# A change to a kernel

A Trainium2 kernel in raw Bass. Each change is traced through the code before it is run; then its result is given, and at the end why.

## The inputs

From the reference program:

~~~python
kernel_name = 'mk_metaformer_d4_conv_nchw128_r4_93643e'
~~~

The reference program's inputs, by name, type and shape:

~~~text
x: float32 [8, 32, 16, 16]
L0_conv_Wq: float32 [32, 32]
L0_conv_bq: float32 [32]
L0_conv_Wk: float32 [32, 32]
L0_conv_bk: float32 [32]
L0_conv_Wv: float32 [32, 32]
L0_conv_bv: float32 [32]
L0_ffn_router_w: float32 [32, 8]
L0_ffn_router_b: float32 [8]
L0_ffn_expert_w: float32 [8, 32, 32]
L0_ffn_expert_b: float32 [8, 32]
L1_conv_W: float32 [32, 32, 3, 3]
L1_ffn_gate_w: float32 [16, 32]
L1_ffn_gate_b: float32 [16]
L1_ffn_weight1: float32 [16, 33, 128]
L1_ffn_weight2: float32 [16, 129, 32]
L2_conv_Wv: float32 [32, 32]
L2_conv_bv: float32 [32]
L2_conv_Wom: float32 [32, 108]
L2_conv_bom: float32 [108]
L2_conv_Wo: float32 [32, 32]
L2_conv_gamma: float32 [32]
L2_conv_beta: float32 [32]
L2_conv_Wc: float32 [32, 32]
L2_ffn_router_w: float32 [32, 8]
L2_ffn_router_b: float32 [8]
L2_ffn_expert_w: float32 [8, 32, 32]
L2_ffn_expert_b: float32 [8, 32]
L3_conv_Wk: float32 [32, 32]
L3_conv_bk: float32 [32]
L3_conv_Wq: float32 [32, 32]
L3_conv_bq: float32 [32]
L3_conv_Wv: float32 [32, 32]
L3_conv_bv: float32 [32]
L3_conv_Wu: float32 [32, 32]
L3_conv_bu: float32 [32]
L3_conv_pos_enc: float32 [4, 3969]
L3_ffn_gate_w: float32 [16, 32]
L3_ffn_gate_b: float32 [16]
L3_ffn_weight1: float32 [16, 33, 128]
L3_ffn_weight2: float32 [16, 129, 32]
~~~

## The kernel

This version passes the check below. Parts that the changes do not touch are left out, as marked.

~~~python
import concourse.bass as bass
from concourse import mybir
from contextlib import ExitStack
B, C, HH, WW = 8, 32, 16, 16
NPIX = HH * WW
P = 128
B4 = P // C
NBH = B // B4
NT = B * NPIX // P
F = NT * C
E8 = 8
E16, HID = 16, 128
HEADS, HC = 4, 8
# ... lines 14 to 21 left out
PRN = 3 * TRIO
# ... lines 23 to 26 left out
ROWS_AFTER = {(1, 1): (0, 1), (1, 2): (1, 2), (2, 0): (2, 3), (2, 1): (3, 4), (2, 2): (4, 6), (3, 0): (6, 7), (3, 1): (7, 8),
              (3, 2): (8, 9)}
HXN = K9 * NPIX
LXW = 96
BIG = 1e30
NEG = -3e38
# ... lines 33 to 48 stand in the diff
XRN = PADW * LINE
SLOT = B * NPIX
# ... lines 51 to 57 stand in the diff
    for g in range(8):
        taps = [(tap + g) % 9 for tap in range(9)]
        on_act, on_dve = taps[:ON_ACT1[g]], taps[ON_ACT1[g]:]
        act += [(g, (tap,)) for tap in on_act]
        paired = 2 * IN_PAIRS[g]
        two += [(g, tuple(on_dve[k:k + 2])) for k in range(0, paired, 2)]
# ... lines 64 to 83 left out
CST_SPEC = [("ident", 128), ("one", 1), ("eps6", 1), ("eps5", 1), ("zero", 1),
# ... lines 85 to 87 left out
CST, NCST = columns(CST_SPEC)
WA_SPEC = [("q0", 128), ("k0", 128), ("v0", 128), ("bq0", 1), ("bk0", 1), ("bv0", 32)]
WA, NWA = columns(WA_SPEC)
# ... lines 91 to 93 left out
WB, NWB = columns(WB_SPEC)
# ... lines 95 to 97 left out
WC, NWC = columns(WC_SPEC)
WD_SPEC = [("q1", 128), ("k1", 128), ("v1", 128), ("bq1", 1), ("bk1", 1), ("bv1", 32), ("u1", 128),
           ("bu1", 32), ("rel", 2 * HEADS * NPIX),
           ("gw1", 256), ("gb1", P), ("w11", E16 * HID), ("w21", E16 * C), ("b21", E16)]
WD, NWD = columns(WD_SPEC)
def metaformer(nc, x_in, cst_in, wa_in, wb_in, wc_in, wd_in, out):
    fp32 = mybir.dt.float32
    ALU, ACT, AX = mybir.AluOpType, mybir.ActivationFunctionType, mybir.AxisListType
    with ExitStack() as ctx:
# ... lines 107 to 111 left out
        def view(t, col, dims, p0=0, n=P):
            if isinstance(t, tuple):
                t, first = t
                col = first + col
            if isinstance(t, Bank):
                t, col = psum, t.at + col
            w = t.shape[1]
            return bass.AP(t, p0 * w + col, [[w, n]] + [list(d) for d in dims])
        sem = lambda name: ctx.enter_context(nc.semaphore(name))
        XT, XN, XNC, YC = sb("XT", F), sb("XN", F), sb("XNC", F), sb("YC", F)
        SQ = sb("SQ", F)
        XC = sb("XC", F)
        cst, wa, wb, wc, wd = sb("cst", NCST), sb("wa", NWA), sb("wb", max(NWB, 2 * PRN)), sb("wc", NWC), sb("wd", NWD)
        s16, mean, var, sd, rstd = (sb(n, NT) for n in ("s16", "mean", "var", "sd", "rstd"))
        QC, VT = sb("QC", HEADS * F), sb("VT", F)
        VZ = sb("VZ", F)
        mx, nm, rs, den, e0 = (sb(n, 64) for n in ("mx", "nm", "rs", "den", "e0"))
        bqh = sb("bqh", HEADS)
# ... lines 130 to 132 left out
        RINGS = sb("RINGS", 18 * F)
        PTS, SM, YG = (RINGS, 0), (RINGS, TURNED * 512), (RINGS, 2 * TURNED * 512)
        PR, EXB = (RINGS, 0), (RINGS, 8 * 512)
        SM3, VM = (RINGS, TURNED * 512), (RINGS, TURNED * 512 + 6 * 512)
# ... lines 137 to 141 left out
        HB, HT, PA = (QC, 0), (QC, F), (QC, 2 * F)
# ... lines 143 to 148 left out
        AM = sb("AM", B * 2 * KG)
        LXA = sb("LXA", B * 2 * LXW)
        VB = sb("VB", B * COLS)
        HX, LXT, XW = (RINGS, 0), (RINGS, 2 * HXN), (RINGS, 2 * HXN + 2 * NPIX)
        HY = sb("HY", B * 2 * HYN)
        PRD = sb("PRD", 2 * PRN)
# ... lines 155 to 161 stand in the diff
        ACT_RING = ((RINGS, 2 * SLOT), (RINGS, 3 * SLOT), (wd, SLOT))
        psum = ctx.enter_context(nc.psum_tensor("bank", [P, 8 * 512], fp32))
        class Bank:
            def __init__(self, i):
                self.at = 512 * i
            def __getitem__(self, key):
# ... lines 168 to 170 left out
        bank = [Bank(i) for i in range(8)]
# ... lines 172 to 178 left out
        def cv(name, n, c=0, p0=0, np_=P):
            return cst[p0:p0 + np_, CST[name] + c:CST[name] + c + n]
        ident = cv("ident", 128)
        head_s = sem("head_loaded")
        x_in_s, cst_s, wa_s, wb_s, wc_s, wd_s, out_s = (
            sem(n) for n in ("x_loaded", "cst_loaded", "wa_loaded", "wb_loaded", "wc_loaded", "wd_loaded", "stored"))
        dve_chain, pool_set, km_clear = sem("dve_chain"), sem("pool_set"), sem("km_clear")
        x_turned, xt_kept, bu_added = sem("x_turned"), sem("xt_kept"), sem("bu_added")
        centred, sq_made = sem("centred"), sem("sq_made")
        var_ready, sd_ready, xn_ready, xn_turned, xnc_ready = (
            sem(n) for n in ("var_ready", "sd_ready", "xn_ready", "xn_turned", "xnc_ready"))
        q_done, k_done, v_done, qc_ready, k0_ready, vt_ready, bqh_ready = (
            sem(n) for n in ("q_done", "k_done", "v_done", "qc_ready", "k0_ready", "vt_ready", "bqh_ready"))
        scored, nm_ready, p_ready, pt_done, pts_ready, pts_by_act, av_done = (
            sem(n) for n in ("scored", "nm_ready", "p_ready", "pt_done", "pts_ready", "pts_by_act", "av_done"))
        vz_clear, vz_ready = sem("vz_clear"), sem("vz_ready")
        yg_ready, yg_turned = sem("yg_ready"), sem("yg_turned")
        kc_ready, vm_ready, scored3, nm3_ready, p3_ready, pt3_done, pts3_dve, pts3_act = (
            sem(n) for n in ("kc_ready", "vm_ready", "scored3", "nm3_ready", "p3_ready", "pt3_done", "pts3_dve", "pts3_act"))
        av3_done, yv_ready, yv_turned = (sem(n) for n in ("av3_done", "yv_ready", "yv_turned"))
        pad_asked, pad_ready = sem("pad_asked"), sem("pad_ready")
        att_ready, att_turned, attc_ready, u_done = (
            sem(n) for n in ("att_ready", "att_turned", "attc_ready", "u_done"))
# ... lines 202 to 207 stand in the diff
            sem(n) for n in ("xr_act", "xr_dve", "xs_loaded", "linear_done", "squared", "l2_done", "d2_ready", "l2_ready",
                             "lo_ready", "lo_turned"))
        d_ready, d_used, a_ready, a_used = (
            sem(n) for n in ("d_ready", "d_used", "a_ready", "a_used"))
        ec_logits, ec_twice, ec_max, ec_exp, g_ready, g_turned, gt_ready, pooled, pa_ready = (
            sem(n) for n in ("ec_logits", "ec_twice", "ec_max", "ec_exp", "g_ready", "g_turned", "gt_ready", "pooled", "pa_ready"))
        h_done, h_ready, o_done, oc_ready, oc_turned, ob_ready, ec_out = (
            sem(n) for n in ("h_done", "h_ready", "o_done", "oc_ready", "oc_turned", "ob_ready", "ec_out"))
        base_ready, mm_ready = sem("base_ready"), sem("mm_ready")
        om_done, om_used, val_done, val_used, lxa_ready, xw_ready, lxa_clear = (
            sem(n) for n in ("om_done", "om_used", "val_done", "val_used", "lxa_ready", "xw_ready", "lxa_clear"))
        def pointed(turn, b):
            return 3 * turn + (1 if b == 0 else 2 if b < B4 else 3)
        t_done, lxt_ready, sel_done, abs_done, hat_ready, dy_ready, hy_abs, hy_apart, hy_ready, hym_ready, prod_done, prod_used = (
            sem(n) for n in ("t_done", "lxt_ready", "sel_done", "abs_done", "hat_ready", "dy_ready", "hy_abs", "hy_apart", "hy_ready",
                             "hym_ready", "prod_done", "prod_used"))
        paired, wo_done = sem("paired"), sem("wo_done")
        smp_ready, smp_turned, sc_ready, mean_done, mean_ready, sum_ready, sum_done, cen_ready, sq_ready, sq_done, bn_ready, dc_ready = (
            sem(n) for n in ("smp_ready", "smp_turned", "sc_ready", "mean_done", "mean_ready", "sum_ready", "sum_done", "cen_ready",
                             "sq_ready", "sq_done", "bn_ready", "dc_ready"))
        bnv_ready, bsd_ready, yc_ready, wc_done = (sem(n) for n in ("bnv_ready", "bsd_ready", "yc_ready", "wc_done"))
        fin_turned, fin_dve, fin_act = sem("fin_turned"), sem("fin_dve"), sem("fin_act")
        block = ctx.enter_context(nc.Block())
        def turned(n, bh):
            return NBH * n + (NBH if n > 2 else 0) + bh + 1
# ... lines 233 to 246 left out
        def _(sp):
# ... lines 248 to 250 left out
            sp.dma_start(cst[:, HEAD:], cst_in[:, HEAD:]).then_inc(cst_s, 16)
# ... lines 252 to 260 left out
            sp.dma_start(wd[:, :], wd_in).then_inc(wd_s, 16)
# ... lines 262 to 267 left out
        def _(pool):
            def ones_row(turn):
                pool.memset(view(PA, 0, [[1, F]], n=C), 0.0).then_inc(pa_set, 1)
                pool.wait_ge(pa_set, 2 * turn + 1)
                pool.memset(view(PA, 0, [[1, F]], C, 1), 1.0).then_inc(pa_set, 1)
# ... lines 273 to 319 left out
                    pairs(turn, b, 0)
                    if b + 1 < B:
                        masked(turn, b + 1)
                    pairs(turn, b, 1)
                    last(turn, b, 0)
                    last(turn, b, 1)
# ... lines 326 to 331 stand in the diff
        def _(act):
            tables = [0]
            def table(func):
                act.activation(spare[:, tables[0]:tables[0] + 1], cv("one", 1), func)
                tables[0] += 1
            def deviations_apart(n, eps, between=None):
                table(ACT.Sqrt)
                for bh in range(NBH):
                    act.wait_ge(centred, NBH * n + bh + 1)
                    act.activation(SQ[:, bh * NPIX:(bh + 1) * NPIX], XN[:, bh * NPIX:(bh + 1) * NPIX],
                                   ACT.Square).then_inc(sq_made, 1)
                    bk, at = NORM_SRC[n][bh]
                    kept = act.activation(XT[:, bh * NPIX:(bh + 1) * NPIX], bk[:, at:at + NPIX], ACT.Copy)
                    if bh:
                        kept.then_inc(xt_kept, 1)
                    act.wait_ge(var_ready, NBH * n + bh + 1)
                    act.activation(sd[:, 8 * bh:8 * bh + 8], var[:, 8 * bh:8 * bh + 8], ACT.Sqrt, scale=1.0 / C,
                                   bias=cv(eps, 1)).then_inc(sd_ready, 1)
                    if bh == 0 and between is not None:
                        between()
            def deviations(n, eps):
                table(ACT.Sqrt)
                for bh in range(NBH):
                    act.wait_ge(centred, NBH * n + bh + 1)
                    act.activation(SQ[:, bh * NPIX:(bh + 1) * NPIX], XN[:, bh * NPIX:(bh + 1) * NPIX],
                                   ACT.Square).then_inc(sq_made, 1)
                for bh in range(NBH):
                    act.wait_ge(var_ready, NBH * n + bh + 1)
                    act.activation(sd[:, 8 * bh:8 * bh + 8], var[:, 8 * bh:8 * bh + 8], ACT.Sqrt, scale=1.0 / C,
                                   bias=cv(eps, 1)).then_inc(sd_ready, 1)
                if NORM_SRC[n] is not None:
                    for bh in range(NBH):
                        bk, at = NORM_SRC[n][bh]
                        ins = act.activation(XT[:, bh * NPIX:(bh + 1) * NPIX], bk[:, at:at + NPIX], ACT.Copy)
                    ins.then_inc(xt_kept, 1)
            def norm(n, eps, then=None):
                deviations(n, eps)
                for bh in range(NBH):
                    act.wait_ge(xn_turned, turned(n, bh))
                    act.activation(XNC[:, bh * NPIX:(bh + 1) * NPIX], bank[NORM_BANKS[n][bh]][:, 0:NPIX],
                                   ACT.Copy).then_inc(xnc_ready, 1)
                if then is not None:
                    table(then)
            def queries0(bh):
                act.wait_ge(q_done, bh + 1)
                act.activation(QC[:, bh * NPIX:(bh + 1) * NPIX], (bank[1], bank[6])[bh][:, 0:NPIX], ACT.Identity,
                               bias=wa[:, WA["bq0"]:WA["bq0"] + 1]).then_inc(qc_ready, 1)
            def attend():
                for s in range(B):
                    if s == 1:
                        queries0(1)
                    if s == B4:
                        act.wait_ge(vz_clear, 1)
                        act.wait_ge(vt_ready, 1)
                        for j in range(2):
                            mine, other = (view(t, at * B4 * C, [[2 * B4 * C, 2], [1, B4 * C]], 64 * j, 64)
                                           for t, at in ((VZ, j), (VT, 1 - j)))
                            act.activation(mine, other, ACT.Copy).then_inc(vz_ready, 1)
                        act.wait_ge(pt_done, TURNED_BY_ACT + 1)
                        act.activation(view(PTS, TURNED_BY_ACT * 512, [[1, 3 * P]]),
                                       turned_bank[TURNED_BY_ACT % 3][:, 0:3 * P], ACT.Copy).then_inc(pts_by_act, 1)
                    act.wait_ge(nm_ready, s + 1)
                    for j in range(2):
                        u, at = 2 * s + j, s * 512 + j * NEAR
                        ins = act.activation(view(SM, at, [[1, NEAR]]), view(SM, at, [[1, NEAR]]), ACT.Exp, scale=-1.0,
                                             bias=nm[:, u:u + 1], accum_out=rs[:, u:u + 1])
                    ins.then_inc(p_ready, 1)
                for bh in range(NBH):
                    if bh:
                        act.wait_ge(pad_asked, 1)
                        act.activation(e0[:, 0:NT], den[:, 0:NT], ACT.Exp).then_inc(pad_ready, 1)
                    act.wait_ge(av_done, bh + 1)
                    act.activation(view(YG, bh * NPIX, [[1, NPIX]]), values_bank[bh][:, 0:NPIX], ACT.Copy).then_inc(yg_ready, 1)
            def top2(turn):
                def keep(s):
                    act.wait_ge(expert_done, turn * 8 + s + 1)
                    act.activation(view(EXB, s * 512, [[1, 512]]), bank[2 + s][:, :], ACT.Copy).then_inc(expert_kept, 1)
                keep(0)
                act.wait_ge(gate_ready, turn + 1)
                act.activation(EX[:, :], LG[:, :], ACT.Exp).then_inc(ex_ready, 1)
# ... lines 412 to 414 left out
                act.activation(GT[:, 0:P], bank[1][:, 0:P], ACT.Copy).then_inc(gwt_ready, 1)
            def expert_choice(turn):
                act.wait_ge(ec_max, turn + 1)
                act.wait_ge(ec_twice, turn + 1)
                act.activation(PB[:, :], bank[3][:, 0:NPIX], ACT.Exp, bias=nm[:, 0:1], accum_out=rs[:, 0:1]).then_inc(ec_exp, 1)
                table(ACT.Gelu)
                act.wait_ge(g_turned, turn + 1)
                act.activation(GT[:, :], bank[2][:, 0:NPIX], ACT.Copy).then_inc(gt_ready, 1)
                act.wait_ge(pooled, turn + 1)
                act.wait_ge(pa_set, 2 * turn + 1)
                act.activation(view(PA, 0, [[1, B], [C, E16]], n=C), view(bank[3], 0, [[E16, B], [1, E16]], n=C),
                               ACT.Copy).then_inc(pa_ready, 1)
                act.wait_ge(h_done, turn + 1)
                act.activation(view(HB, 0, [[1, F]]), bank[4][:, :], ACT.Gelu).then_inc(h_ready, 1)
                act.wait_ge(h_turned, turn + 1)
                act.activation(view(HT, 0, [[1, F]]), bank[0][:, :], ACT.Copy).then_inc(ht_ready, 1)
            act.dma_start(cst[:, 0:HEAD], cst_in[:, 0:HEAD]).then_inc(head_s, 16)
            act.wait_ge(head_s, 16)
            norm(0, "eps6", then=ACT.Exp)
            act.wait_ge(wa_s, 16)
            act.wait_ge(cst_s, 16)
            queries0(0)
# ... lines 437 to 443 stand in the diff
                g, (tap,) = ACT_JOBS[k]
                out, x = every(ACT_RING[k % len(ACT_RING)], tap) if bh is None else every_other(ACT_RING[k % len(ACT_RING)], tap, bh)
                return act.activation(out, x, ACT.Abs, scale=-1.0, bias=view(wb, WB["lw"] + 9 * g + tap, [[1, 1]]))
            for bh in range(NBH):
                act.wait_ge(xn_turned, NBH * 2 + 2 * bh + 1)
                spread_out(lambda o, i: act.activation(o, i, ACT.Copy), bh, 0).then_inc(xr_act, 1)
# ... lines 450 to 466 left out
            def points_out(i):
                act.wait_ge(t_done, i + 1)
                after(act, sel_done, 9 * (i - 1))
                act.activation(view(LXT, i % 2 * NPIX, [[1, NPIX]], n=LXW), bank[7][0:LXW, 0:NPIX],
                               ACT.Copy).then_inc(lxt_ready, 1)
            def rows_apart(turn, rows):
                act.wait_ge(lxa_ready, pointed(turn, B4))
                for r in range(*rows):
                    ins = act.activation(view(HY, B4 * 2 * HYN + r, [[HYN, 2 * B4], [NR, 3], [3 * NR, 3 * G]]),
                                         view(LY, B4 * 2 * KG, [[KG, 2 * B4], [3 * G, 3], [1, 3 * G]]), ACT.Abs, scale=-1.0,
                                         bias=cv("yg", 1, r))
                ins.then_inc(hy_apart, 1)
            def rows_hat(i):
# ... lines 480 to 487 left out
                act.activation(hy, hy, ACT.Relu, scale=-1.0, bias=cv("one", 1)).then_inc(hy_ready, 1)
            def hats(i, t):
# ... lines 490 to 493 left out
                act.activation(view(HX, hx, [[NPIX, 3], [1, NPIX]]), view(bank[4], 0, [[512, 3], [1, NPIX]]), ACT.Abs,
                               bias=cv("mx", 1)).then_inc(abs_done, 1)
                act.wait_ge(abs_done, 3 * i + t + 1)
                act.activation(view(HX, hx, [[1, 3 * NPIX]]), view(HX, hx, [[1, 3 * NPIX]]), ACT.Relu, scale=-1.0,
                               bias=cv("one", 1)).then_inc(hat_ready, 1)
            def deform(turn, src, src_ready, counts):
                after(act, val_done, NBH * turn)
                for bh in range(NBH):
                    act.wait_ge(src_ready, counts[bh])
                    act.activation(view(XW, bh * NR * NA * WW, [[NA * WW, NR], [WW, NA], [1, WW]]),
                                   view(src, bh * NPIX, [[WW, NR], [7 * WW, NA], [1, WW]]), ACT.Copy).then_inc(xw_ready, 1)
                act.wait_ge(lxa_ready, pointed(turn, 0))
                act.activation(view(MM, 0, [[KG, 2], [1, KG]]), view(bank[4], 2 * KG, [[3 * KG, 2], [1, KG]]),
                               ACT.Copy).then_inc(mm_ready, 1)
                for b in range(B):
                    i = B * turn + b
                    if b == 0:
                        points_out(i)
                        act.wait_ge(lxa_ready, pointed(turn, 1))
                        act.activation(view(MM, 2 * KG, [[KG, 2], [2 * KG, B4 - 1], [1, KG]]),
                                       view(bank[0], 2 * KG, [[512, 2], [3 * KG, B4 - 1], [1, KG]]), ACT.Copy).then_inc(mm_ready, 1)
# ... lines 515 to 525 left out
                for bh in range(NBH):
                    act.wait_ge(smp_turned, NBH * turn + bh + 1)
                    act.activation(YC[:, bh * NPIX:(bh + 1) * NPIX], bank[7 - bh][:, 0:NPIX], ACT.Copy).then_inc(sc_ready, 1)
                act.wait_ge(mean_ready, turn + 1)
                for bh in range(NBH):
# ... lines 531 to 533 left out
                    act.activation(D2[:, bh * NPIX:(bh + 1) * NPIX], bank[4 - 4 * bh][:, 0:NPIX], ACT.Square, bias=c1[:, 0:1],
                                   accum_out=c2[:, 3 * bh:3 * bh + 1]).then_inc(sq_ready, 1)
                table(ACT.Sqrt)
# ... lines 537 to 539 left out
                if turn == 0:
                    for bh in range(NBH):
                        act.activation(YC[:, bh * NPIX:(bh + 1) * NPIX], ACC[:, bh * NPIX:(bh + 1) * NPIX], ACT.Relu,
                                       scale=c1[:, 2:3], bias=wc[:, WC["beta"]:WC["beta"] + 1]).then_inc(dc_ready, 1)
            act.wait_ge(wc_s, 16)
            deform(0, XNC, xnc_ready, (7, 8))
# ... lines 546 to 557 stand in the diff
                    u, at = 2 * s + j, s % 6 * 512 + j * 256
# ... lines 559 to 566 stand in the diff
                after(act, av3_done, gr - 1)
                act.activation(view(PTS, s % TURNED * 512, [[1, 512]]), turned3_bank[s % 3][:, :], ACT.Copy).then_inc(pts3_act, 1)
# ... lines 569 to 576 stand in the diff
                        act.wait_ge(av3_done, 4)
                        act.activation(view(YV, 0, [[1, NPIX]]), values3_bank[:, 0:NPIX], ACT.Copy).then_inc(yv_ready, 1)
            weights(GROUPS3 - 1)
            act.wait_ge(av3_done, 8)
            act.activation(view(YV, NPIX, [[1, NPIX]]), values3_bank[:, NPIX:F], ACT.Copy).then_inc(yv_ready, 1)
            act.wait_ge(att_turned, 1)
            act.activation(YC[:, :], bank[1][:, :], ACT.Copy).then_inc(attc_ready, 1)
            norm(7, "eps5", then=ACT.Exp)
            expert_choice(1)
            act.wait_ge(fin_turned, NBH)
            act.activation(XC[:, NPIX:F], bank[6][:, 0:NPIX], ACT.Copy).then_inc(fin_act, 1)
        @block.vector
        def _(dve):
# ... lines 590 to 594 left out
            def tiles(t, col=0):
                return view(t, col, [[C, NT], [1, C]])
            def per_tile(t):
                return view(t, 0, [[1, NT], [0, C]])
            def norm(n, sums=None, first=0, step=1, meanwhile=None):
                half = NT // 2
                of = lambda t, bh: view(t, bh * NPIX, [[C, half], [1, C]])
                x = lambda bh: of(XT, bh) if sums is None else view(*NORM_SRC[n][bh], [[C, half], [1, C]])
                per_tile = lambda t, bh: view(t, bh * half, [[1, half], [0, C]])
                one = lambda t, bh: t[:, bh * half:(bh + 1) * half]
                if n in APART:
                    for bh in range(NBH):
                        dve.wait_ge(sums, first + step * bh)
                        link(dve.tensor_reduce(one(s16, bh), x(bh), AX.X, ALU.add))
                        dve.scalar_tensor_tensor(of(XN, bh), per_tile(s16, bh), -1.0 / C, x(bh), ALU.mult, ALU.add).then_inc(centred, 1)
                        dve.wait_ge(sq_made, NBH * n + bh + 1)
                        dve.tensor_reduce(one(var, bh), of(SQ, bh), AX.X, ALU.add).then_inc(var_ready, 1)
                        if bh and meanwhile is not None:
                            meanwhile()
                        dve.wait_ge(sd_ready, NBH * n + bh + 1)
                        link(dve.reciprocal(one(rstd, bh), one(sd, bh)))
                        dve.tensor_tensor(of(XN, bh), of(XN, bh), per_tile(rstd, bh), ALU.mult).then_inc(xn_ready, 1)
                    dve.wait_ge(xn_ready, NBH * (n + 1))
                    return
                for bh in range(NBH):
                    if sums is not None:
                        dve.wait_ge(sums, first + step * bh)
                    ins = dve.tensor_reduce(one(s16, bh), x(bh), AX.X, ALU.add)
                    links[0] += 1
                    ins.then_inc(dve_chain, 1)
                for bh in range(NBH):
                    dve.wait_ge(dve_chain, links[0] - 1 + bh)
                    dve.scalar_tensor_tensor(of(XN, bh), per_tile(s16, bh), -1.0 / C, x(bh), ALU.mult,
                                             ALU.add).then_inc(centred, 1)
                for bh in range(NBH):
                    dve.wait_ge(sq_made, NBH * n + bh + 1)
                    dve.tensor_reduce(one(var, bh), of(SQ, bh), AX.X, ALU.add).then_inc(var_ready, 1)
                for bh in range(NBH):
                    dve.wait_ge(sd_ready, NBH * n + bh + 1)
                    link(dve.reciprocal(one(rstd, bh), one(sd, bh)))
                    dve.tensor_tensor(of(XN, bh), of(XN, bh), per_tile(rstd, bh), ALU.mult).then_inc(xn_ready, 1)
                dve.wait_ge(xn_ready, NBH * (n + 1))
# ... lines 637 to 663 left out
            def top2(turn):
                by_e = lambda t: view(t, 0, [[E8, NT], [1, E8]])
                one = lambda t: view(t, 0, [[1, NT], [0, E8]])
                keys = view(cst, CST["keys"], [[0, NT], [1, E8]])
# ... lines 668 to 824 left out
            def values(turn, bh):
# ... lines 826 to 828 left out
            def sample(i, t, half):
# ... lines 830 to 833 left out
                dve.tensor_tensor(view(prd(i, half), t * TRIO, [[3 * COLS, GP], [6 * NR, CG], [1, 6 * NR]]),
                                  view(bank[q % 2 * 2], 0, [[512, GP], [6 * NR, CG], [1, 6 * NR]]),
                                  view(HY, (i % B * 2 + half) * HYN + t * 3 * G * NR, [[6 * NR, GP], [0, CG], [1, 6 * NR]]),
                                  ALU.mult).then_inc(prod_used, 1)
# ... lines 838 to 861 left out
            def deform(turn):
# ... lines 863 to 885 left out
                dve.tensor_scalar(c1[:, 0:1], bank[3][:, 0:1], -1.0, None, ALU.mult).then_inc(mean_ready, 1)
# ... lines 887 to 898 left out
                dve.tensor_tensor(c1[:, 2:3], c1[:, 3:4], wc[:, WC["gamma"]:WC["gamma"] + 1], ALU.mult).then_inc(bn_ready, 1)
                dve.wait_ge(bn_ready, turn + 1)
            deform(0)
            deform(1)
            for bh in range(NBH):
                half = lambda t: t[:, bh * NPIX:(bh + 1) * NPIX]
                link(dve.tensor_scalar(half(ACC), half(ACC), c1[:, 2:3], wc[:, WC["beta"]:WC["beta"] + 1], ALU.mult, ALU.add))
# ... lines 906 to 924 stand in the diff
                after(dve, pt3_done, s - 5)
                for j in range(2):
                    u, at = 2 * s + j, s % 6 * 512 + j * 256
                    ins = dve.tensor_tensor_reduce(view(SM3, at, [[1, 256]]), scores3_bank[i][:, j * 256:j * 256 + 256],
                                                   view(wd, WD["rel"] + (j * HEADS + h) * NPIX, [[1, NPIX]]),
# ... lines 930 to 932 left out
                dve.wait_ge(pt3_done, s + 1)
                after(dve, av3_done, s // 4 - 1)
                dve.tensor_copy(view(PTS, s % TURNED * 512, [[1, 512]]), turned3_bank[s % 3][:, :]).then_inc(pts3_dve, 1)
            for gr in range(GROUPS3):
                for i in range(4):
# ... lines 938 to 944 stand in the diff
            link(dve.reciprocal(den[:, :], rs[:, :]))
            dve.wait_ge(yv_turned, 1)
            for bh in range(NBH):
                for j in range(2):
                    at = (2 * bh + j) * P
                    ins = dve.tensor_tensor(view(Y2, at, [[C, B4], [HC, HEADS], [1, HC]]),
                                            view(bank[0], at, [[C, B4], [HC, HEADS], [1, HC]]),
                                            view(den, 32 * bh + j, [[2, B4], [8, HEADS], [0, HC]]), ALU.mult)
            ins.then_inc(att_ready, 1)
            norm(7, u_done, 1, 0)
            expert_choice(1, wd, {"b2": WD["b21"]})
# ... lines 956 to 958 left out
        def _(pe):
# ... lines 960 to 963 left out
            def keep_warm(bk, count):
                for _ in range(count):
                    pe.matmul(bk[:, 0:P], ident, ident, start=True, stop=True)
            def residual(bk, col, x0, n):
                pe.matmul(bk[:, col:col + n], ident, XT[:, x0:x0 + n], start=True, stop=False, skip_group_check=True)
            def norm(n):
                keep_warm(bank[NORM_BANKS[n][1]], FILL[n])
                for bh in range(NBH):
                    pe.wait_ge(xn_ready, NBH * n + bh + 1)
                    for half in range(2):
                        g = 2 * bh + half
                        ins = pe.transpose(bank[NORM_BANKS[n][bh]][:, half * P:(half + 1) * P],
                                           XN[:, g * P:(g + 1) * P], ident)
                    ins.then_inc(xn_turned, 1)
            def w_(t, at, n=P, p0=0, np_=P):
                return t[p0:p0 + np_, at:at + n]
            def project(t, at, banks, spare_bank):
                pe.wait_ge(xnc_ready, 12)
                pe.matmul(banks[0][:, :], w_(t, at["k"]), XNC[:, :], start=True, stop=True).then_inc(k_done, 1)
                pe.matmul(banks[1][:, :], w_(t, at["q"]), XNC[:, :], start=True, stop=True).then_inc(q_done, 1)
                for g in range(4):
                    ins = pe.matmul(banks[2][:, g * P:(g + 1) * P], XNC[:, g * P:(g + 1) * P], w_(t, at["v"]),
                                    start=True, stop=True)
                ins.then_inc(v_done, 1)
                keep_warm(spare_bank, FILL_KEYS)
            def attend():
                def scores(bh):
                    pe.wait_ge(k0_ready, bh + 1)
                    pe.wait_ge(qc_ready, bh + 1)
# ... lines 993 to 1015 left out
                def values(bh):
# ... lines 1017 to 1050 left out
            def top2(turn, w, at, nx):
                ones = view(cst, CST["one"], [[0, P]], n=1)
                pe.matmul(bank[1][:, 0:P], ones, view(w, at["rb"], [[0, NT], [1, E8]], n=1), start=True, stop=False,
                          skip_group_check=True)
# ... lines 1055 to 1079 left out
                for bh in range(NBH):
                    pe.matmul(moe_out[bh][0][:, 0:NPIX], GT[:, 0:P], w_(w, at["eb"] + bh * NPIX, NPIX), start=False, stop=False,
                              skip_group_check=True)
# ... lines 1083 to 1098 left out
            def expert_choice(turn, w, at, nx):
                for bk, done in ((bank[1], ec_logits), (bank[3], ec_twice)):
                    for bh in range(NBH):
                        pe.wait_ge(xnc_ready, 2 * nx - 1 + bh)
# ... lines 1103 to 1105 left out
                if turn:
                    pe.wait_ge(xt_kept, 7)
# ... lines 1108 to 1110 left out
                else:
                    pe.wait_ge(xt_kept, 3)
# ... lines 1113 to 1130 left out
                for e in range(E16):
                    q, j = divmod(e, 4)
                    ins = pe.matmul(bank[4][C * j:C * (j + 1), q * HID:(q + 1) * HID], view(PA, e * C, [[1, C]], n=C + 1),
                                    w[0:C + 1, at["w1"] + e * HID:at["w1"] + (e + 1) * HID], start=True, stop=True,
                                    skip_group_check=True)
# ... lines 1136 to 1149 left out
                pe.transpose(bank[1][:, 0:C], OC[:, :], cst[0:C, CST["ident"]:CST["ident"] + C]).then_inc(oc_turned, 1)
                keep_warm(bank[5], FILL_HOP)
                pe.wait_ge(ob_ready, turn + 1)
                if turn:
                    for bh in range(NBH):
                        pe.matmul(bank[(7, 6)[bh]][:, 0:NPIX], OB[:, bh * P:(bh + 1) * P], GX[:, :], start=False, stop=True,
                                  skip_group_check=True).then_inc(fin_turned, 1)
                else:
                    for g in range(4):
                        bh, half = divmod(g, 2)
                        ins = pe.matmul(bank[7][:, g * P:(g + 1) * P], GX[:, half * P:(half + 1) * P],
                                        OB[:, bh * P:(bh + 1) * P], start=False, stop=True, skip_group_check=True)
# ... lines 1162 to 1165 left out
            norm(0)
            pe.wait_ge(cst_s, 16)
            pe.wait_ge(wa_s, 16)
            attend()
            pe.wait_ge(yg_ready, 2)
            for g in range(4):
                ins = pe.transpose(bank[4][:, g * P:(g + 1) * P], view(YG, g * P, [[1, P]]), ident)
            ins.then_inc(yg_turned, 1)
# ... lines 1174 to 1181 stand in the diff
                        for half in range(2):
                            t = 8 * bh + 4 * half + 2 * pair + j
                            for copy in range(4):
                                ins = pe.matmul(view(bank[(0, 1, 3, 4)[2 * bh + pair]], j * NPIX + half * P, [[1, P]],
                                                     C * copy, C), XN[:, t * C:(t + 1) * C], ident, start=True, stop=True,
                                                skip_group_check=True)
                    ins.then_inc(xn_turned, 1)
            keep_warm(bank[5], FILL_SPREAD)
            two_images = lambda slot, j: view(slot, 2 * j * WW, [[B * WW, HH], [1, 2 * WW]])
            def sum_over(weights, ky, j, bk, **flags):
                return pe.matmul(bk[32 * j:32 * j + 32, :], weights,
                                 view(XS, xr_at(3 * ky, 2 * j), [[LINE, HH], [PADW, 2], [1, WW]], n=3 * C), skip_group_check=True, **flags)
# ... lines 1194 to 1220 left out
            pe.wait_ge(xt_kept, 2)
# ... lines 1222 to 1233 left out
            def based():
                pe.wait_ge(base_ready, 1)
                pe.matmul(bank[4][:, 0:6 * KG], ident, base[:, :], start=True, stop=False, skip_group_check=True)
                for half in range(2):
                    pe.matmul(bank[half][:, 0:9 * KG], ident, view(base, half * 3 * KG, [[0, 3], [1, 3 * KG]]), start=True, stop=False,
                              skip_group_check=True)
# ... lines 1240 to 1274 left out
            def deform(turn, src):
                def offsets(bk, at, b, count, half):
                    g = 2 * (b // B4) + half
                    pe.matmul(bk[:, at:at + count * 3 * KG], src[:, g * P:(g + 1) * P],
                              w_(wc, WC["om"] + b % B4 * 3 * KG, count * 3 * KG), start=(b == B4), stop=True,
                              skip_group_check=True).then_inc(om_done, 1)
                def values(bh, first, end):
# ... lines 1282 to 1299 left out
                pe.wait_ge(*((dc_ready, 2) if turn else (xnc_ready, 8)))
# ... lines 1301 to 1340 left out
                pe.matmul(bank[3][:, 0:1], w_(wc, WC["wo4"]), c1[:, 1:2], start=True, stop=True).then_inc(mean_done, 1)
                mixed(1)
                keep_warm(bank[5], FILL_BN[0])
                for bh in range(NBH):
                    pe.wait_ge(sq_ready, NBH * turn + bh + 1)
                    ins = pe.matmul(bank[2][:, 0:1], cv("avg", P), c2[:, 3 * bh:3 * bh + 1], start=(bh == 0), stop=bool(bh),
                                    skip_group_check=True)
# ... lines 1348 to 1351 left out
                else:
                    keep_warm(bank[5], FILL_BN[1])
            pe.wait_ge(xnc_ready, 7)
            deform(0, XNC)
# ... lines 1356 to 1358 left out
            pe.wait_ge(xt_kept, 4)
            for bh in range(NBH):
                residual(halves_out[bh][0], 0, bh * NPIX, NPIX)
            for bh in range(NBH):
                pe.wait_ge(yc_ready, bh + 1)
                for half in range(2):
                    g = 2 * bh + half
                    ins = pe.matmul(halves_out[bh][0][:, half * P:(half + 1) * P], YC[:, g * P:(g + 1) * P], w_(wc, WC["wc"]),
                                    start=False, stop=True, skip_group_check=True)
# ... lines 1368 to 1382 stand in the diff
                            after(pe, nm3_ready, 4 * (gr - 1) + i + 1)
                        ins = pe.matmul(scores3_bank[i][:, j * 256:j * 256 + 256],
                                        view(QC, h * F + bh * NPIX + j * P, [[1, P]], 32 * i, 32),
                                        view(KC, bh * NPIX, [[1, NPIX]], 32 * i, 32), start=True, stop=True)
                        if j:
                            ins.then_inc(scored3, 1)
# ... lines 1389 to 1395 stand in the diff
                    if i == ON_ACT:
                        pe.wait_ge(pts3_act, gr + 1)
                    else:
                        pe.wait_ge(pts3_dve, 3 * gr + i + 1 - (i > ON_ACT))
                for j in range(2):
                    for kt in range(2):
                        ins = pe.transpose(turned3_bank[s % 3][:, (2 * kt + j) * P:(2 * kt + j + 1) * P],
                                           view(SM3, s % 6 * 512 + (2 * j + kt) * P, [[1, P]]), ident)
                ins.then_inc(pt3_done, 1)
            def values3(gr):
                bh, h = divmod(gr, HEADS)
# ... lines 1407 to 1413 stand in the diff
                    for i in range(4):
                        s = 4 * gr + i
                        ins = pe.matmul(values3_bank[32 * i:32 * i + 32, bh * NPIX:(bh + 1) * NPIX],
                                        view(VM, h * F + ((2 * bh + kt) * B4 + i) * C, [[1, C]]),
                                        view(PTS, s % TURNED * 512 + kt * NPIX, [[1, NPIX]]),
# ... lines 1419 to 1429 stand in the diff
                turn3(4 * gr + 2)
                if gr:
                    values3(gr - 1)
                turn3(4 * gr + 3)
            keep_warm(bank[3], FILL_DRAIN)
            values3(GROUPS3 - 1)
            pe.wait_ge(bu_added, 1)
            residual(bank[2], 0, 0, F)
            pe.wait_ge(yv_ready, 2)
            for g in range(4):
                ins = pe.transpose(bank[0][:, g * P:(g + 1) * P], view(YV, g * P, [[1, P]]), ident)
            ins.then_inc(yv_turned, 1)
            keep_warm(bank[3], FILL_DRAIN)
# ... lines 1443 to 1461 left out
    for half in range(2):
# ... lines 1463 to 1493 left out
    put("keys", np.tile(E8 - np.arange(E8), (P, 1)))
    put("dtaps", on_dve[p % C // 4])
    return c
def _layouts(np, a):
# ... lines 1498 to 1556 left out
    for half in range(2):
# ... lines 1558 to 1561 left out
    wd = pack(WD, NWD, {"q1": blocks(a["L3_conv_Wq"].T), "k1": blocks(a["L3_conv_Wk"].T),
# ... lines 1563 to 1580 left out
~~~

## The check

Each version is built for the chip and then run in the instruction-level simulator with its race detector on. The run must end, and the outputs must be finite and agree with the reference within bounds. A version can fail by a data race, a semaphore race, a deadlock, NaN or inf, wrong values, a read of memory that it has not written, or a refusal by the build. The simulator fills memory that was never written with NaN and refuses most reads of bytes that still belong to an earlier tile. The race detector takes semaphore waits and drains, with what follows from them, as order. Queue order serves between TensorE's matmuls and transposes, except in the row-tile case below; on another engine it does not order a compute instruction's write after an earlier compute instruction's read, whatever the distance. It also counts as data races, when nothing orders them, two engines on one PSUM bank and 32-partition quadrant, reads included; two matmuls from different row tiles of one tiling mode into one bank and quadrant; and two Pool instructions in which different Q7 cores both read or both write the same 16 partitions, the cores being counted from each operand's start partition. A wait on an engine's compute instruction covers its earlier compute instructions. Most reads of SBUF or PSUM bytes last written under another tensor's name are refused, padding included.

## Change 1, to the kernel above

~~~diff
--- before.py
+++ after.py
@@ -33,16 +33,16 @@
 TURNED = 8
 NEAR = 12 * WW
 TURNED_BY_ACT = 2
-NORM_BANKS = ((0, 7), (0, 3), (0, 1), (0, 5), (5, 3), (0, 5), (0, 1), (0, 5))
+NORM_BANKS = ((0, 7), (0, 3), (0, 1), (0, 5), (5, 3), (0, 5), (0, 6), (0, 5))
 FAR = 2.0 ** 100
-APART = (2,)
+APART = (6,)
 FILL_BN = (6, 6)
 FILL_LAST = 1
 FILL_TAIL, FILL_HATS = 12, 2
-FILL_KEYS = 3
+FILL_KEYS, FILL_FIRST, FILL_QUERIES = 3, 1, 2
 FILL_GATES, FILL_PAIR = 4, 2
 FILL, FILL_EC = (13, 18, 12, 6, 5, 9, 12, 8), 2
-FILL_HOP, FILL_PROB, FILL_DRAIN = 2, 8, 3
+FILL_HOP, FILL_PROB, FILL_DRAIN = 2, 4, 3
 GROUPS3 = 8
 ON_ACT = 2
 LINE = B * PADW
@@ -51,7 +51,7 @@
 ON_ACT1 = (4, 4, 4, 4, 4, 4, 3, 3)
 IN_PAIRS = (2, 1, 1, 1, 1, 1, 1, 1)
 ONE, TWO, ABS, SQUARE_TIME, D2_TIME = 12, 37, 20, 23, 11
-FILL_SPREAD, FILL_APART = 6, (1, 3)
+FILL_SPREAD = 6
 LINEAR_AT, SQUARE_AT, NORM_AT, D2_AT = 8, 11, 36, 27
 def distance_jobs():
     act, one, two = [], [], []
@@ -155,7 +155,7 @@
         SMT = sb("SMT", F)
         def prd(i, half):
             return (wb if i % 2 else PRD, half * PRN)
-        KC, YV = (PRD, 0), (PRD, F)
+        KC, YV, QS = (PRD, 0), (PRD, F), (PRD, 2 * F)
         K0 = (YC, 0)
         XR, XS = (PRD, 0), (PRD, XRN)
         DVE_RING = ((RINGS, 0), (RINGS, SLOT), (wd, 0))
@@ -202,6 +202,7 @@
         routed, gate_ready, ex_ready, expert_done, expert_kept, weighed = (
             sem(n) for n in ("routed", "gate_ready", "ex_ready", "expert_done", "expert_kept", "weighed"))
         halved, last_halved, mixed_done = sem("halved"), sem("last_halved"), sem("mixed_done")
+        qs_ready, heads_ready = sem("qs_ready"), sem("heads_ready")
         pa_set, h_turned, ht_ready = sem("pa_set"), sem("h_turned"), sem("ht_ready")
         gw_ready, gw_turned, gwt_ready = (sem(n) for n in ("gw_ready", "gw_turned", "gwt_ready"))
         xr_act, xr_dve, xs_loaded, linear_done, squared, l2_done, d2_ready, l2_ready, lo_ready, lo_turned = (
@@ -326,6 +327,15 @@
             pool.wait_ge(prod_done, 2 * B * 6)
             pool.memset(view(VM, 0, [[1, HEADS * F]]), 0.0).then_inc(km_clear, 1)
             top2(1)
+            pool.wait_ge(wd_s, 16)
+            for gr in range(1, GROUPS3):
+                bh, h = divmod(gr, HEADS)
+                pool.wait_ge(qs_ready, bh + 1)
+                pool.tensor_tensor(QC[:, h * F + bh * NPIX:h * F + (bh + 1) * NPIX], view(QS, bh * NPIX, [[1, NPIX]]),
+                                   view(cst, CST["hm"] + h, [[0, NPIX]]), ALU.mult).then_inc(heads_ready, 1)
+            pool.wait_ge(xt_kept, 6)
+            pool.tensor_tensor(view(XT, 0, [[C, NT], [1, C]]), view(XT, 0, [[C, NT], [1, C]]), view(wd, WD["bu1"], [[0, NT], [1, C]]),
+                               ALU.add).then_inc(bu_added, 1)
             pool.wait_ge(scored3, 4 * GROUPS3)
             ones_row(1)
         @block.scalar
@@ -437,7 +447,7 @@
             attend()
             norm(1, "eps5", then=ACT.Exp)
             top2(0)
-            deviations_apart(2, "eps6")
+            deviations(2, "eps6")
             act.wait_ge(wb_s, 16)
             act.wait_ge(pool_set, 1)
             def distance(k, bh=None):
@@ -546,12 +556,17 @@
             deform(1, YC, dc_ready, (1, 2))
             norm(5, "eps5", then=ACT.Exp)
             top2(1)
-            norm(6, "eps6", then=ACT.Exp)
+            def first_half():
+                act.wait_ge(xn_turned, turned(6, 0))
+                act.activation(XNC[:, 0:NPIX], bank[NORM_BANKS[6][0]][:, 0:NPIX], ACT.Copy).then_inc(xnc_ready, 1)
+            deviations_apart(6, "eps6", first_half)
+            act.wait_ge(wd_s, 16)
+            act.wait_ge(bqh_ready, 1)
             act.wait_ge(q_done, 3)
-            act.wait_ge(bqh_ready, 1)
-            def heads(h):
-                act.activation(QC[:, h * F:(h + 1) * F], bank[7][:, :], ACT.Identity, scale=cv("hm", 1, h),
-                               bias=bqh[:, h:h + 1]).then_inc(qc_ready, 1)
+            act.activation(QC[:, 0:NPIX], bank[4][:, 0:NPIX], ACT.Identity, scale=cv("hm", 1, 0), bias=bqh[:, 0:1]).then_inc(qc_ready, 1)
+            act.activation(view(QS, 0, [[1, NPIX]]), bank[4][:, 0:NPIX], ACT.Identity,
+                           bias=wd[:, WD["bq1"]:WD["bq1"] + 1]).then_inc(qs_ready, 1)
+            table(ACT.Exp)
             def probabilities(s):
                 act.wait_ge(nm3_ready, s + 1)
                 for j in range(2):
@@ -559,8 +574,6 @@
                     ins = act.activation(view(SM3, at, [[1, 256]]), view(SM3, at, [[1, 256]]), ACT.Exp, scale=-1.0,
                                          bias=nm[:, u:u + 1], accum_out=rs[:, u:u + 1])
                 ins.then_inc(p3_ready, 1)
-            for h in range(3):
-                heads(h)
             def weights(gr):
                 s = 4 * gr + ON_ACT
                 act.wait_ge(pt3_done, s + 1)
@@ -569,8 +582,6 @@
             for gr in range(GROUPS3):
                 for i in range(4):
                     probabilities(4 * gr + i)
-                    if gr == 0 and i == 0:
-                        heads(3)
                     if gr and i == 0:
                         weights(gr - 1)
                     if gr == 5 and i == 0:
@@ -906,19 +917,27 @@
                 dve.tensor_tensor(half(YC), half(ACC), half(XNC), ALU.add).then_inc(yc_ready, 1)
             norm(5, wc_done, 1)
             top2(1)
-            norm(6, mixed_done, 3)
             dve.wait_ge(wd_s, 16)
             dve.tensor_scalar(bqh[:, :], cv("hm", HEADS), wd[:, WD["bq1"]:WD["bq1"] + 1], None, ALU.mult)\
                .then_inc(bqh_ready, 1)
-            dve.wait_ge(k_done, 3)
-            dve.tensor_scalar(view(KC, 0, [[1, F]]), bank[6][:, :], wd[:, WD["bk1"]:WD["bk1"] + 1], None, ALU.add).then_inc(kc_ready, 1)
-            dve.wait_ge(v_done, 2)
-            dve.wait_ge(km_clear, 1)
-            by_head = lambda t, o, step: view(t, o, [[HC, HEADS], [step, NT], [1, HC]])
-            dve.tensor_tensor(view(VM, 0, [[F + HC, HEADS], [C, NT], [1, HC]]), by_head(bank[5], 0, C),
-                              by_head(wd, WD["bv1"], 0), ALU.add).then_inc(vm_ready, 1)
-            dve.wait_ge(xt_kept, 6)
-            dve.tensor_tensor(tiles(XT), tiles(XT), view(wd, WD["bu1"], [[0, NT], [1, C]]), ALU.add).then_inc(bu_added, 1)
+            def keys3(bh):
+                dve.wait_ge(k_done, 3 + bh)
+                dve.tensor_scalar(view(KC, bh * NPIX, [[1, NPIX]]), bank[(1, 6)[bh]][:, 0:NPIX], wd[:, WD["bk1"]:WD["bk1"] + 1], None,
+                                  ALU.add).then_inc(kc_ready, 1)
+            def values_by_head(bh):
+                by_head = lambda t, o, step: view(t, o, [[HC, HEADS], [step, NT // 2], [1, HC]])
+                dve.wait_ge(v_done, 2 + bh)
+                dve.wait_ge(km_clear, 1)
+                dve.tensor_tensor(view(VM, bh * NPIX, [[F + HC, HEADS], [C, NT // 2], [1, HC]]), by_head(bank[(5, 7)[bh]], bh * NPIX, C),
+                                  by_head(wd, WD["bv1"], 0), ALU.add).then_inc(vm_ready, 1)
+            def second_half():
+                keys3(1)
+                dve.wait_ge(q_done, 4)
+                dve.tensor_scalar(view(QS, NPIX, [[1, NPIX]]), bank[6][:, NPIX:F], wd[:, WD["bq1"]:WD["bq1"] + 1], None,
+                                  ALU.add).then_inc(qs_ready, 1)
+                values_by_head(1)
+            norm(6, mixed_done, 3, meanwhile=lambda: keys3(0))
+            values_by_head(0)
             def extremes(s):
                 h, i = s // 4 % HEADS, s % 4
                 dve.wait_ge(scored3, s + 1)
@@ -938,7 +957,12 @@
                     extremes(4 * gr + i)
                     if gr and i % 2:
                         weights(4 * gr - 4 + i)
+                if gr == 0:
+                    dve.wait_ge(xn_turned, turned(6, 1))
+                    dve.tensor_copy(XNC[:, NPIX:F], bank[NORM_BANKS[6][1]][:, 0:NPIX]).then_inc(xnc_ready, 1)
                 weights(4 * gr)
+                if gr == 0:
+                    second_half()
             weights(4 * GROUPS3 - 3)
             weights(4 * GROUPS3 - 1)
             dve.wait_ge(p3_ready, 4 * GROUPS3)
@@ -1174,8 +1198,8 @@
             norm(1)
             pe.wait_ge(wb_s, 16)
             top2(0, wb, {"r": WB["r0"], "rb": WB["rb0"], "eb": WB["eb0"], "ew": WB["ew0"]}, 2)
+            keep_warm(bank[NORM_BANKS[2][1]], FILL[2])
             for bh in range(NBH):
-                keep_warm(bank[NORM_BANKS[2][1]] if bh == 0 else bank[5], FILL_APART[bh])
                 pe.wait_ge(xn_ready, NBH * 2 + bh + 1)
                 for pair in range(2):
                     for j in range(2):
@@ -1368,15 +1392,35 @@
                 ins.then_inc(wc_done, 1)
             norm(5)
             top2(1, wc, {"r": WC["r1"], "rb": WC["rb1"], "eb": WC["eb1"], "ew": WC["ew1"]}, 5)
-            norm(6)
+            def turn_half(bh):
+                pe.wait_ge(xn_ready, NBH * 6 + bh + 1)
+                for half in range(2):
+                    g = 2 * bh + half
+                    ins = pe.transpose(bank[NORM_BANKS[6][bh]][:, half * P:(half + 1) * P], XN[:, g * P:(g + 1) * P], ident)
+                ins.then_inc(xn_turned, 1)
+            def project3(bh, keys, queries, values):
+                mine = XNC[:, bh * NPIX:(bh + 1) * NPIX]
+                pe.wait_ge(xnc_ready, 11 + bh)
+                pe.matmul(keys, w_(wd, WD["k1"]), mine, start=True, stop=True, skip_group_check=True).then_inc(k_done, 1)
+                pe.matmul(queries, w_(wd, WD["q1"]), mine, start=True, stop=True, skip_group_check=True).then_inc(q_done, 1)
+                for half in range(2):
+                    g = 2 * bh + half
+                    ins = pe.matmul(values[:, half * P:(half + 1) * P], XNC[:, g * P:(g + 1) * P], w_(wd, WD["v1"]), start=True,
+                                    stop=True, skip_group_check=True)
+                ins.then_inc(v_done, 1)
+            keep_warm(bank[0], FILL_FIRST)
+            turn_half(0)
+            keep_warm(bank[5], FILL_QUERIES)
             pe.wait_ge(wd_s, 16)
-            project(wd, {"q": WD["q1"], "k": WD["k1"], "v": WD["v1"]}, (bank[6], bank[7], bank[5]), bank[4])
+            project3(0, bank[1][:, 0:NPIX], bank[4][:, 0:NPIX], bank[5][:, 0:NPIX])
             def scores3(gr):
                 bh, h = divmod(gr, HEADS)
-                if bh == 0:
-                    pe.wait_ge(qc_ready, 2 + h + 1)
-                if gr == 0:
-                    pe.wait_ge(kc_ready, 1)
+                if gr:
+                    pe.wait_ge(heads_ready, gr)
+                else:
+                    pe.wait_ge(qc_ready, 3)
+                if h == 0:
+                    pe.wait_ge(kc_ready, bh + 1)
                 for j in range(2):
                     for i in range(4):
                         if j == 0:
@@ -1389,7 +1433,12 @@
             def turn3(s):
                 pe.wait_ge(p3_ready, s + 1)
                 if s == 0:
+                    pe.wait_ge(qs_ready, 1)
+                if s == 1:
                     pe.wait_ge(vm_ready, 1)
+                if s == 2:
+                    pe.wait_ge(kc_ready, 2)
+                    pe.wait_ge(qs_ready, 2)
                 if s >= 3:
                     copied = s - 3
                     gr, i = divmod(copied, 4)
@@ -1407,7 +1456,7 @@
                 pe.wait_ge(pts3_act, gr + 1)
                 pe.wait_ge(pts3_dve, 3 * gr + 3)
                 if gr == 0:
-                    pe.wait_ge(qc_ready, 2 + HEADS)
+                    pe.wait_ge(vm_ready, 2)
                 if gr == HEADS:
                     pe.wait_ge(yv_ready, 1)
                 for kt in range(2):
@@ -1419,11 +1468,13 @@
                                         start=(h == 0 and kt == 0), stop=(h == HEADS - 1 and kt == 1), skip_group_check=True)
                 ins.then_inc(av3_done, 1)
             scores3(0)
-            keep_warm(bank[4], FILL_PROB)
+            pe.wait_ge(xt_kept, 6)
+            turn_half(1)
+            keep_warm(bank[7], FILL_PROB)
             for gr in range(GROUPS3):
                 turn3(4 * gr)
                 if gr == 0:
-                    keep_warm(bank[6], FILL_DRAIN)
+                    project3(1, bank[6][:, 0:NPIX], bank[6][:, NPIX:F], bank[7][:, NPIX:F])
                 if gr + 1 < GROUPS3:
                     scores3(gr + 1)
                 turn3(4 * gr + 1)
~~~

### Trace

1. The hunks, in order.
- `NORM_BANKS[6]` goes from (0, 1) to (0, 6); `APART` from (2,) to (6,); fill counts change.
- `FILL_APART` is removed.
- `QS = (PRD, 2 * F)` is a new region in `PRD`.
- New semaphores `qs_ready`, `heads_ready`.
- Pool: seven masked `QC` writes from `QS`; the `bu1` add on `XT` moves here from DVE.
- ACT: norm 2 uses `deviations`.
- ACT: norm 6 uses `deviations_apart` with `first_half`; head 0 and `QS` half 0 come from bank 4.
- ACT: both `heads` call sites are removed.
- DVE: `bqh` moves before norm 6; `keys3`, `values_by_head`, `second_half` work by half, on banks 1, 5, 6, 7.
- DVE: after `extremes(0..3)`, bank 6 is copied to `XNC[:, 256:512]`, then `second_half`.
- PE: norm 2 warm-up moves out of the loop.
- PE: `turn_half`, `project3`, new waits in `scores3`, `turn3`, `values3`.
- PE: `turn_half(1)` after `scores3(0)`, `project3(1)` after `turn3(0)`.

2. Constants: NPIX 256, F 512, NT 16, NBH 2. `turned(6, 0)` = 12 + 2 + 1 = 15, `turned(6, 1)` = 16. `xnc_ready` is 10 after norm 5, since norm 2 never raises it; the old `project` waited for 12 after norm 6, which agrees with `11 + bh`.

3. Norm 2. Do the non-apart forms match? ACT `deviations` and the DVE loop use the same counts as norms 1, 3, 5; `xt_kept` rises once in both forms. The ACT copies from the source banks follow `var_ready` 5 and 6, which follow DVE's last bank read, so there is no bank conflict. The `XT` copy now comes after the last `sd_ready`, so `xn_ready` 6 no longer follows the copy of half 0. PE's spread writes banks 0, 1, 3, 4 after `xn_ready` 5 and 6. `NORM_SRC[2]` is left out. `top2` keeps experts from `bank[2 + s]` and its gates use bank 1; which banks `moe_out` holds is not printed, so the overlap cannot be formed.

4. Norm 6, apart. In ACT, bh 0 runs Square, the `XT` copy from the source bank, Sqrt, then `first_half`. The copy follows `centred` 13, so DVE's read of that bank is done. With `norm(6, mixed_done, 3)` the halves have separate counts, 3 and 4. For bh 1 DVE reads the second source while ACT may copy from the first; the passing apart form for norm 2 has separate banks through `moe_out[bh]`, and `top2(1)` feeds norm 6 the same way.

5. Does the chain to the first scores close? DVE bh 0 raises `xn_ready` 13. PE `turn_half(0)` raises `xn_turned` 15. ACT `first_half` raises `xnc_ready` 11. `project3(0)` raises `k_done` 3, `q_done` 3, `v_done` 2. DVE bh 1 waits `sq_made` 14, which ACT raises after `first_half`, then `keys3(0)` waits `k_done` 3, met. ACT Sqrt needs `var_ready` 14, raised before `meanwhile`. No cycle there.

6. Group 0. ACT raises `qc_ready` 3 and `qs_ready` 1. `scores3(0)` waits those 3 and `kc_ready` 1. `turn_half(1)` waits `xt_kept` 6 and `xn_ready` 14, both raised earlier. DVE `extremes(0..3)` needs `scored3` 4, then the copy raises `xnc_ready` 12. `turn3(0)` needs `p3_ready` 1. `project3(1)` runs; DVE `weights(0)` needs `pt3_done` 1, then `second_half` needs `k_done` 4, `q_done` 4, `v_done` 3, all from `project3(1)`. `scores3(1)` needs `heads_ready` 1, from Pool after `qs_ready` 1. `turn3(2)` waits `kc_ready` 2 and `qs_ready` 2, which DVE raises before `extremes(4)`. The waits resolve.

7. Semaphore order. `xnc_ready` 11 is ACT's and 12 is DVE's; the DVE copy follows `scored3` 4, which follows PE's wait on 11. `qs_ready` 1 is ACT's and 2 is DVE's; the DVE increment follows `q_done` 4, issued after `turn3(0)` waited `qs_ready` 1. Both are ordered. `heads_ready` is Pool's alone, gr 1..7 giving 1..7, as `pe.wait_ge(heads_ready, gr)` expects.

8. Bank 6. `turn_half(1)` overwrites it only after `xt_kept` 6, which covers ACT's copy of either source. DVE's copy reads it before `xnc_ready` 12; `project3(1)` writes it after that wait. Is there a conflict within `second_half`? `keys3(1)` waits only `k_done` 4 and reads `bank[6][:, 0:NPIX]`:
`pe.matmul(keys, ...).then_inc(k_done, 1)`
`pe.matmul(queries, ...).then_inc(q_done, 1)`
For bh 1 the call is `project3(1, bank[6][:, 0:NPIX], bank[6][:, NPIX:F], bank[7][:, NPIX:F])`. Keys and queries share bank 6, all 128 partitions.

9. What does DVE know before `keys3(1)`? Its waits since the copy are those of `weights(0)`: `dve.wait_ge(pt3_done, s + 1)` with s = 0, and `after(dve, av3_done, -1)`. `pt3_done` 1 comes from `turn3(0)`, which PE issues before `project3(1)`. Then `dve.wait_ge(k_done, 3 + bh)` = 4 covers the keys matmul and earlier ones, not the next. `dve.wait_ge(q_done, 4)` stands after the `keys3(1)` call.

10. In the other direction, the queries matmul follows the keys matmul with no wait; PE first waits `kc_ready` 2 at `turn3(2)`. So the DVE read of columns 0 to 255 and the PE write of columns 256 to 511 in bank 6 are unordered both ways. The Trainium skill, in PSUM — Partial Sum Buffer, states that a different address in the same bank and quadrant still collides. For bh 0 the keys sit in bank 1 and the queries in bank 4, so only the second half has this pair. It is a PSUM bank conflict present on every schedule.

11. The remaining places. `turn3(0)` waits `qs_ready` 1 and `turn3(1)` waits `vm_ready` 1, guarding ACT's and DVE's reads of banks 4 and 5; `turn3(2)` waits for both bank 6 readers. `values3(0)` waits `vm_ready` 2 before bank 7 is reused. `values_by_head(1)` reads bank 7 after `v_done` 3, the last write of `project3(1)`. `keep_warm(bank[7])` follows `xt_kept` 6.

12. Pool. Operands are SBUF only and start at partition 0. `QS` is written under `PRD` before each read, behind `qs_ready`. Values: (q + bq) × hm equals q × hm + `bqh`. Only the head 0, half 0 block comes from ACT; gr 4 writes `QC[:, 256:512]`, gr 7 writes columns 1792 to 2047. The `XT` add follows `xt_kept` 6 and PE reads after `bu_added` 1. `PRN` is not fully printed, so whether 2·PRN holds 1536 columns cannot be summed.

13. `keep_warm(bank[0], FILL_FIRST)` and `keep_warm(bank[5], FILL_QUERIES)`: some of the earlier readers of those banks, or the waits for them, lie in left-out lines of `top2`.

14. Weighing. No deadlock and no semaphore race shows in the printed lines. The norm 2 bank question and the `PRD` size rest on unprinted lines and are only possible faults. The certain fault is step 10: `keys3(1)` reads bank 6 on DVE while the queries matmul may write it. The forecast is a data race, a PSUM bank conflict.

Verdict before the run: it fails with a data race (chance of passing: 7 in 100).

### Result

The version failed with a data race.

~~~text
PsumBankConflict: PSUM bank conflict (core 0): DVE READ(bank) and the earlier PE WRITE(bank) both use PSUM bank 6, partitions 0-31, and nothing orders them: the earlier instruction is PE instruction #1756 and engine DVE is only synchronized with PE instructions through #1755.
Prior Instruction I-4831 :  PE Matmult out=[dt.float32@bank_set+3328:[[4096, 128], [1, 256]]] in=[dt.float32@XNC_set+256:[[512, 128], [1, 256]], dt.float32@wd_set:[[5586, 128], [1, 128]]] start_tensor_calc=True stop_tensor_calc=True tile_size=(128, 128) tile_position=(0, 0)  update:S[q_done]++1
Current Instruction I-2364 : DVE TensorScalarPtr wait:S[k_done]>=4 out=[dt.float32@PRD_set+256:[[5184, 128], [1, 256]]] in=[dt.float32@bank_set+3072:[[4096, 128], [1, 256]], dt.float32@wd_set+385:[[5586, 128], [1, 1]]] op0=AluOpType.add reverse0=False op1=AluOpType.bypass reverse1=False apply_transpose=False is_tensor_scalar_addr=False is_scalar_tensor_tensor=False is_tensor_tensor_scan=False negate_second_output=False  update:S[kc_ready]++1
~~~

## Trying a fix

Step 10 found this: the DVE read waiting `k_done` 4 is `keys3(1)`, and the unordered PE write raising `q_done` is the queries matmul of `project3(1)`, both in bank 6. The repair tried here puts `q_done` 4 before that read.

~~~diff
--- before.py
+++ after.py
@@ -932,6 +932,6 @@
                                   by_head(wd, WD["bv1"], 0), ALU.add).then_inc(vm_ready, 1)
             def second_half():
+                dve.wait_ge(q_done, 4)
                 keys3(1)
-                dve.wait_ge(q_done, 4)
                 dve.tensor_scalar(view(QS, NPIX, [[1, NPIX]]), bank[6][:, NPIX:F], wd[:, WD["bq1"]:WD["bq1"] + 1], None,
                                   ALU.add).then_inc(qs_ready, 1)
~~~

With `q_done` 4 waited first, both bank 6 writes of `project3(1)` precede both DVE reads, and `turn3(2)` still waits for those reads. No cycle arises: `project3(1)` needs only `xnc_ready` 12, raised before `second_half`. Counts and space stay the same; the message shows a `PRD` row of 5184 columns, enough for `QS`. The remaining risk is a hidden fault in norm 2 or around unprinted bank lists, which looks small. Chance of passing: 89 in 100.

The patched version passed the check.

The run confirms that waiting `q_done` 4 before `keys3(1)` closes the conflict and that no hidden fault shows in the check; the patched version was not run on a chip. The patch cures the fault. It gives up only the overlap of the key read with the queries matmul, which was the conflict itself. Issuing the queries matmul before the keys matmul in `project3` would also do, since `k_done` would then cover both; no run tested that.

## Why change 1 failed

A reader of a PSUM bank must be ordered against each matmul into that bank and quadrant, whatever columns it reads; the rule is the one that step 10 takes from the Trainium skill. Before the change, `project` gave keys, queries and values banks 6, 7 and 5, so `k_done` alone sufficed.

A chip would be harmed where the two accesses overlap in time (not run): by that page, overlapping accesses raise `PSUM_COLLISION` and the reader mostly gets wrong data.

The trace in hindsight. Step 10 decided it, on the bank layout of step 8 and the waits listed in step 9. One sentence of step 4 is false: DVE's read of the second source cannot overlap ACT's copy from the first. DVE starts bh 1 only after waiting `sd_ready` 13, which ACT raises on the Sqrt that follows that copy, so the wait covers the copy. In step 6, `scores3(0)` waits `qc_ready` 3 and `kc_ready` 1, not `qs_ready` 1; that wait stands in `turn3(0)`.

The rest of that sentence in step 4 rested on a guess about `moe_out` and `NORM_SRC[6]`, both left out. Step 11 took banks 4, 5, 6 and 7 to be the next ones written without `turned3_bank` or `values3_bank` being printed. Steps 3, 12 and 13 stayed open on left-out lines.

The patched version differs from the failing one only in the place of `dve.wait_ge(q_done, 4)`, so for the check the norm 2 `XT` copy, the size of `PRD` (the message prints 5184 columns against 1536 needed) and the two `keep_warm` banks are no faults.

To carry over. When a change packs two matmul outputs into one PSUM bank, check that a VectorE or ScalarE read of either output is ordered against every matmul that writes that bank and quadrant, not only the one that produced the columns read.
